# Filler matmuls in the tensor-engine program of the relational phase

A Trainium2 kernel in raw Bass, reviewed for correctness before it was run.

## The reference

~~~python
import numpy as np
import jax
import jax.numpy as jnp
def _softmax(x, axis=-1):
    return jax.nn.softmax(x, axis=axis)
def _gelu(x):
    return jax.nn.gelu(x, approximate=True)
def _silu(x):
    return jax.nn.silu(x)
def _sigmoid(x):
    return jax.nn.sigmoid(x)
def _layernorm(x, axis=-1, eps=1e-05):
    m = jnp.mean(x, axis=axis, keepdims=True)
    v = jnp.var(x, axis=axis, keepdims=True)
    return (x - m) / jnp.sqrt(v + eps)
def _scatter_add(tgt, idx, src, axis=0):
    return tgt.at[idx].add(src)
def _segment_sum(src, seg, n):
    return jax.ops.segment_sum(src, seg, n)
kernel_name = 'mk_adj_ffn_d2_adj_r2_3c74ca'
def setup_inputs(seed: int=0):
    np.random.seed(seed)
    _w = jnp.asarray
    def _rec_inputs():
        import jax
        import jax.numpy as jnp
        _gk = jax.random.key(seed)
        x = -0.0002928 + 1 * jax.random.normal(jax.random.fold_in(_gk, 1), (128, 64, 128), jnp.float32)
        _a = jax.random.bernoulli(jax.random.fold_in(_gk, 2), 0.125, (128, 64, 64))
        adj = _a.astype(jnp.int32)
        _nm = jnp.ones((128, 64), dtype=bool)
        nodemask = jnp.where(_nm, 1.0, 0.0).astype(jnp.float32)
        return (x, adj, nodemask)
    x, adj, nodemask = _rec_inputs()
    def _L0_gnn_setup():
        import jax, jax.numpy as jnp
        import numpy as np
        OUT = 128
        NUM_LAYERS = 3
        def _gru_cell(inp, h, w_ih, w_hh, b_ih, b_hh):
            gi = inp @ w_ih.T + b_ih
            gh = h @ w_hh.T + b_hh
            i_r, i_z, i_n = jnp.split(gi, 3, axis=-1)
            h_r, h_z, h_n = jnp.split(gh, 3, axis=-1)
            r = jax.nn.sigmoid(i_r + h_r)
            z = jax.nn.sigmoid(i_z + h_z)
            n = jnp.tanh(i_n + r * h_n)
            return (1.0 - z) * n + z * h
        key = jax.random.key(seed)
        ks = jax.random.split(key, 8)
        B, N, D = (32, 256, 128)
        x = jax.random.normal(ks[0], (B, N, D), dtype=jnp.float32)
        adj = jax.random.randint(ks[1], (B, N, N), 0, 2, dtype=jnp.int32)
        s = 1.0 / np.sqrt(OUT)
        weight = jax.random.uniform(ks[2], (NUM_LAYERS, OUT, OUT), jnp.float32, -s, s)
        w_ih = jax.random.uniform(ks[3], (3 * OUT, OUT), jnp.float32, -s, s)
        w_hh = jax.random.uniform(ks[4], (3 * OUT, OUT), jnp.float32, -s, s)
        b_ih = jax.random.uniform(ks[5], (3 * OUT,), jnp.float32, -s, s)
        b_hh = jax.random.uniform(ks[6], (3 * OUT,), jnp.float32, -s, s)
        return {'x': x, 'adj': adj, 'weight': weight, 'w_ih': w_ih, 'w_hh': w_hh, 'b_ih': b_ih, 'b_hh': b_hh}
    _L0_gnn_all = _L0_gnn_setup()
    _L0_gnn_in = {k: v for k, v in _L0_gnn_all.items() if k in ('weight', 'w_ih', 'w_hh', 'b_ih', 'b_hh')}
    del _L0_gnn_all
    def _L0_ffn_setup():
        import jax, jax.numpy as jnp
        import numpy as np
        B, S, D, H, E, K = (8, 4096, 128, 512, 8, 2)
        key = jax.random.key(seed)
        ks = jax.random.split(key, 7)
        s_in = 1.0 / np.sqrt(D)
        s_hid = 1.0 / np.sqrt(H)
        return {'x': jax.random.normal(ks[0], (B, S, D), dtype=jnp.float32), 'Wg': jax.random.uniform(ks[1], (E, D), jnp.float32, -s_in, s_in), 'bg': jax.random.uniform(ks[2], (E,), jnp.float32, -s_in, s_in), 'W1': jax.random.uniform(ks[3], (E, H, D), jnp.float32, -s_in, s_in), 'b1': jax.random.uniform(ks[4], (E, H), jnp.float32, -s_in, s_in), 'W2': jax.random.uniform(ks[5], (E, D, H), jnp.float32, -s_hid, s_hid), 'b2': jax.random.uniform(ks[6], (E, D), jnp.float32, -s_hid, s_hid)}
    _L0_ffn_all = _L0_ffn_setup()
    _L0_ffn_in = {k: v for k, v in _L0_ffn_all.items() if k in ('Wg', 'bg', 'W1', 'b1', 'W2', 'b2')}
    del _L0_ffn_all
    def _L1_gnn_setup():
        import jax, jax.numpy as jnp
        import numpy as np
        D_MODEL = 128
        NUM_REL = 40
        def _direction(x, W, Wg, b, bg, adj, rel_ids):
            h = x @ W.T
            g = h @ Wg.T
            vals = (h[:, :, None, :] + b) * jax.nn.sigmoid(g[:, :, None, :] + bg)
            onehot = (adj[..., None] == rel_ids).astype(h.dtype)
            return jnp.einsum('bnmr,bmrd->bnd', onehot, vals)
        key = jax.random.key(seed)
        ks = jax.random.split(key, 16)
        B, N, d = (2, 256, D_MODEL)
        s = 0.02
        inp = {'node': jax.random.normal(ks[0], (B, N, d), dtype=jnp.float32), 'node_mask': jnp.ones((B, N), dtype=jnp.float32), 'adj_mat': jax.random.randint(ks[1], (B, N, N), 0, 41, dtype=jnp.int32), 'W_fwd': jax.random.normal(ks[2], (d, d), dtype=jnp.float32) * s, 'W_bwd': jax.random.normal(ks[3], (d, d), dtype=jnp.float32) * s, 'W_loop': jax.random.normal(ks[4], (d, d), dtype=jnp.float32) * s, 'Wg_fwd': jax.random.normal(ks[5], (d, d), dtype=jnp.float32) * s, 'Wg_bwd': jax.random.normal(ks[6], (d, d), dtype=jnp.float32) * s, 'Wg_loop': jax.random.normal(ks[7], (d, d), dtype=jnp.float32) * s, 'b_fwd': jax.random.normal(ks[8], (NUM_REL - 1, d), dtype=jnp.float32) * s, 'b_bwd': jax.random.normal(ks[9], (NUM_REL - 1, d), dtype=jnp.float32) * s, 'b_loop': jax.random.normal(ks[10], (1, d), dtype=jnp.float32) * s, 'bg_fwd': jax.random.normal(ks[11], (NUM_REL - 1, d), dtype=jnp.float32) * s, 'bg_bwd': jax.random.normal(ks[12], (NUM_REL - 1, d), dtype=jnp.float32) * s, 'bg_loop': jax.random.normal(ks[13], (1, d), dtype=jnp.float32) * s}
        return inp
    _L1_gnn_all = _L1_gnn_setup()
    _L1_gnn_in = {k: v for k, v in _L1_gnn_all.items() if k in ('W_fwd', 'W_bwd', 'W_loop', 'Wg_fwd', 'Wg_bwd', 'Wg_loop', 'b_fwd', 'b_bwd', 'b_loop', 'bg_fwd', 'bg_bwd', 'bg_loop')}
    del _L1_gnn_all
    def _L1_ffn_setup():
        import jax, jax.numpy as jnp
        import numpy as np
        TOP_K = 2
        LN_EPS = 1e-05
        key = jax.random.key(seed)
        ks = jax.random.split(key, 8)
        B, S, D, E, H = (16, 512, 128, 8, 512)
        x = jax.random.normal(ks[0], (B, S, D), dtype=jnp.float32)
        Wr = jax.random.normal(ks[1], (D, E), dtype=jnp.float32) * 0.1
        br = jnp.zeros((E,), dtype=jnp.float32)
        ln_g = jnp.ones((E, D), dtype=jnp.float32)
        ln_b = jnp.zeros((E, D), dtype=jnp.float32)
        W1 = jax.random.normal(ks[2], (E, D, H), dtype=jnp.float32) * (1.0 / np.sqrt(D))
        b1 = jnp.zeros((E, H), dtype=jnp.float32)
        W2 = jax.random.normal(ks[3], (E, H, D), dtype=jnp.float32) * (1.0 / np.sqrt(H))
        b2 = jnp.zeros((E, D), dtype=jnp.float32)
        return {'x': x, 'Wr': Wr, 'br': br, 'ln_g': ln_g, 'ln_b': ln_b, 'W1': W1, 'b1': b1, 'W2': W2, 'b2': b2}
    _L1_ffn_all = _L1_ffn_setup()
    _L1_ffn_in = {k: v for k, v in _L1_ffn_all.items() if k in ('Wr', 'br', 'ln_g', 'ln_b', 'W1', 'b1', 'W2', 'b2')}
    del _L1_ffn_all
    return {'x': x, 'adj': adj, 'nodemask': nodemask, 'L0_gnn_weight': _L0_gnn_in['weight'], 'L0_gnn_w_ih': _L0_gnn_in['w_ih'], 'L0_gnn_w_hh': _L0_gnn_in['w_hh'], 'L0_gnn_b_ih': _L0_gnn_in['b_ih'], 'L0_gnn_b_hh': _L0_gnn_in['b_hh'], 'L0_ffn_Wg': _L0_ffn_in['Wg'], 'L0_ffn_bg': _L0_ffn_in['bg'], 'L0_ffn_W1': _L0_ffn_in['W1'], 'L0_ffn_b1': _L0_ffn_in['b1'], 'L0_ffn_W2': _L0_ffn_in['W2'], 'L0_ffn_b2': _L0_ffn_in['b2'], 'L1_gnn_W_fwd': _L1_gnn_in['W_fwd'], 'L1_gnn_W_bwd': _L1_gnn_in['W_bwd'], 'L1_gnn_W_loop': _L1_gnn_in['W_loop'], 'L1_gnn_Wg_fwd': _L1_gnn_in['Wg_fwd'], 'L1_gnn_Wg_bwd': _L1_gnn_in['Wg_bwd'], 'L1_gnn_Wg_loop': _L1_gnn_in['Wg_loop'], 'L1_gnn_b_fwd': _L1_gnn_in['b_fwd'], 'L1_gnn_b_bwd': _L1_gnn_in['b_bwd'], 'L1_gnn_b_loop': _L1_gnn_in['b_loop'], 'L1_gnn_bg_fwd': _L1_gnn_in['bg_fwd'], 'L1_gnn_bg_bwd': _L1_gnn_in['bg_bwd'], 'L1_gnn_bg_loop': _L1_gnn_in['bg_loop'], 'L1_ffn_Wr': _L1_ffn_in['Wr'], 'L1_ffn_br': _L1_ffn_in['br'], 'L1_ffn_ln_g': _L1_ffn_in['ln_g'], 'L1_ffn_ln_b': _L1_ffn_in['ln_b'], 'L1_ffn_W1': _L1_ffn_in['W1'], 'L1_ffn_b1': _L1_ffn_in['b1'], 'L1_ffn_W2': _L1_ffn_in['W2'], 'L1_ffn_b2': _L1_ffn_in['b2']}
def reference(x, adj, nodemask, L0_gnn_weight, L0_gnn_w_ih, L0_gnn_w_hh, L0_gnn_b_ih, L0_gnn_b_hh, L0_ffn_Wg, L0_ffn_bg, L0_ffn_W1, L0_ffn_b1, L0_ffn_W2, L0_ffn_b2, L1_gnn_W_fwd, L1_gnn_W_bwd, L1_gnn_W_loop, L1_gnn_Wg_fwd, L1_gnn_Wg_bwd, L1_gnn_Wg_loop, L1_gnn_b_fwd, L1_gnn_b_bwd, L1_gnn_b_loop, L1_gnn_bg_fwd, L1_gnn_bg_bwd, L1_gnn_bg_loop, L1_ffn_Wr, L1_ffn_br, L1_ffn_ln_g, L1_ffn_ln_b, L1_ffn_W1, L1_ffn_b1, L1_ffn_W2, L1_ffn_b2):
    import jax
    import jax.numpy as jnp
    def _L0_gnn_ref(x, adj, weight, w_ih, w_hh, b_ih, b_hh):
        import jax, jax.numpy as jnp
        import numpy as np
        OUT = 128
        NUM_LAYERS = 3
        def _gru_cell(inp, h, w_ih, w_hh, b_ih, b_hh):
            gi = inp @ w_ih.T + b_ih
            gh = h @ w_hh.T + b_hh
            i_r, i_z, i_n = jnp.split(gi, 3, axis=-1)
            h_r, h_z, h_n = jnp.split(gh, 3, axis=-1)
            r = jax.nn.sigmoid(i_r + h_r)
            z = jax.nn.sigmoid(i_z + h_z)
            n = jnp.tanh(i_n + r * h_n)
            return (1.0 - z) * n + z * h
        A = (adj != 0).astype(x.dtype)
        h = x
        L = weight.shape[0]
        for i in range(L):
            m = jnp.einsum('bnd,de->bne', h, weight[i])
            aggr = jnp.einsum('bst,bsd->btd', A, m)
            h = _gru_cell(aggr, h, w_ih, w_hh, b_ih, b_hh)
        return h
    def _L0_ffn_ref(x, Wg, bg, W1, b1, W2, b2):
        import jax, jax.numpy as jnp
        import numpy as np
        B, S, D, H, E, K = (8, 4096, 128, 512, 8, 2)
        gate_scores = jnp.einsum('bsd,ed->bse', x, Wg) + bg
        topk_scores, topk_idx = jax.lax.top_k(gate_scores, K)
        topk_probs = jax.nn.softmax(topk_scores, axis=-1)
        combine = jnp.sum(topk_probs[..., None] * jax.nn.one_hot(topk_idx, E, dtype=x.dtype), axis=-2)
        out = jnp.zeros_like(x)
        for e in range(E):
            h = jax.nn.relu(jnp.einsum('bsd,hd->bsh', x, W1[e]) + b1[e])
            y = jnp.einsum('bsh,dh->bsd', h, W2[e]) + b2[e]
            out = out + combine[..., e:e + 1] * y
        return out
    def _L1_gnn_ref(node, node_mask, adj_mat, W_fwd, W_bwd, W_loop, Wg_fwd, Wg_bwd, Wg_loop, b_fwd, b_bwd, b_loop, bg_fwd, bg_bwd, bg_loop):
        import jax, jax.numpy as jnp
        import numpy as np
        D_MODEL = 128
        NUM_REL = 40
        def _direction(x, W, Wg, b, bg, adj, rel_ids):
            h = x @ W.T
            g = h @ Wg.T
            vals = (h[:, :, None, :] + b) * jax.nn.sigmoid(g[:, :, None, :] + bg)
            onehot = (adj[..., None] == rel_ids).astype(h.dtype)
            return jnp.einsum('bnmr,bmrd->bnd', onehot, vals)
        rels = jnp.arange(2, NUM_REL + 1, dtype=adj_mat.dtype)
        rel1 = jnp.array([1], dtype=adj_mat.dtype)
        adj_t = jnp.swapaxes(adj_mat, -1, -2)
        out = _direction(node, W_fwd, Wg_fwd, b_fwd, bg_fwd, adj_mat, rels)
        out = out + _direction(node, W_bwd, Wg_bwd, b_bwd, bg_bwd, adj_t, rels)
        out = out + _direction(node, W_loop, Wg_loop, b_loop, bg_loop, adj_t, rel1)
        return jax.nn.relu(out)
    def _L1_ffn_ref(x, Wr, br, ln_g, ln_b, W1, b1, W2, b2):
        import jax, jax.numpy as jnp
        import numpy as np
        TOP_K = 2
        LN_EPS = 1e-05
        B, S, D = x.shape
        N = B * S
        xt = x.reshape(N, D)
        logits = xt @ Wr + br
        probs = jax.nn.softmax(logits, axis=-1)
        top_p, top_idx = jax.lax.top_k(probs, TOP_K)
        weights = top_p / top_p.sum(axis=-1, keepdims=True)
        mu = xt.mean(axis=-1, keepdims=True)
        var = ((xt - mu) ** 2).mean(axis=-1, keepdims=True)
        xn = (xt - mu) * jax.lax.rsqrt(var + LN_EPS)
        xe = xn[None, :, :] * ln_g[:, None, :] + ln_b[:, None, :]
        h = jax.nn.gelu(jnp.einsum('end,edh->enh', xe, W1) + b1[:, None, :], approximate=False)
        y = jnp.einsum('enh,ehd->end', h, W2) + b2[:, None, :]
        y_tok = jnp.transpose(y, (1, 0, 2))
        sel = jnp.take_along_axis(y_tok, top_idx[:, :, None], axis=1)
        out = (weights[:, :, None] * sel).sum(axis=1)
        return out.reshape(B, S, D)
    x = x + _L0_gnn_ref(_layernorm(x, axis=-1), adj, L0_gnn_weight, L0_gnn_w_ih, L0_gnn_w_hh, L0_gnn_b_ih, L0_gnn_b_hh)
    x = x + _L0_ffn_ref(_layernorm(x, axis=-1), L0_ffn_Wg, L0_ffn_bg, L0_ffn_W1, L0_ffn_b1, L0_ffn_W2, L0_ffn_b2)
    x = x + _L1_gnn_ref(_layernorm(x, axis=-1), nodemask, adj, L1_gnn_W_fwd, L1_gnn_W_bwd, L1_gnn_W_loop, L1_gnn_Wg_fwd, L1_gnn_Wg_bwd, L1_gnn_Wg_loop, L1_gnn_b_fwd, L1_gnn_b_bwd, L1_gnn_b_loop, L1_gnn_bg_fwd, L1_gnn_bg_bwd, L1_gnn_bg_loop)
    x = x + _L1_ffn_ref(_layernorm(x, axis=-1), L1_ffn_Wr, L1_ffn_br, L1_ffn_ln_g, L1_ffn_ln_b, L1_ffn_W1, L1_ffn_b1, L1_ffn_W2, L1_ffn_b2)
    return x
_drawn_inputs = setup_inputs
def setup_inputs(seed=0):
    import zlib
    import numpy as np
    out = dict(_drawn_inputs(seed))
    spreads = {'L1_ffn_br': (0.0, 0.1),
     'L1_ffn_ln_g': (1.0, 0.2),
     'L1_ffn_ln_b': (0.0, 0.1),
     'L1_ffn_b1': (0.0, 0.1),
     'L1_ffn_b2': (0.0, 0.1)}
    factors = {'L1_gnn_Wg_loop': 2.772, 'L1_gnn_bg_loop': 4.938}
    for name, (base, spread) in spreads.items():
        noise = np.random.default_rng([zlib.crc32(name.encode()), seed]).standard_normal(out[name].shape)
        drawn = base * np.exp(spread * noise) if base else spread * noise
        out[name] = jnp.asarray(drawn.astype(out[name].dtype))
    for name, factor in factors.items():
        out[name] = (out[name] * factor).astype(out[name].dtype)
    return out
~~~

## The kernel before

This version passed the check below.

Parts that the change does not touch are left out, as marked.

~~~python
import math
from contextlib import ExitStack
import concourse.bass as bass
from concourse import mybir
F32 = mybir.dt.float32
F16 = mybir.dt.float16
I32 = mybir.dt.int32
ALU = mybir.AluOpType
ACT = mybir.ActivationFunctionType
AX_X = mybir.AxisListType.X
P = 128
NODES = 64
E = 8
HID = 512
CH = HID // P
LAYERS = 3
QUAD = 4
GT = 4
GW = GT * P
BLK = 512
HALF = BLK // 2
RING = 3
ROW = 2 * P + 8
EARLY = 5 * RING
CARRY = 4
RELS = 39
AS = 16.0
WS = 64.0
PS = AS * WS
EPS = 1e-5
BIG = 3.0e38
# ... lines 32 to 40 left out
def program(nc, ins, out):
    TOK = ins["x"].shape[0] * NODES
    NT = TOK // P
    NG = NT // GT
    FULL = (2 * TOK - E * (BLK - 1)) // BLK // RING * RING
    HALVES = (2 * TOK - FULL * BLK + E * (HALF - 1)) // HALF
    HALVES += -HALVES % (2 * RING)
    NBLK = FULL + HALVES // 2
# ... lines 49 to 51 left out
    with ExitStack() as ctx:
        def sb(name, shape, dt, c=ctx):
            return c.enter_context(nc.sbuf_tensor(name, shape, dt))
        CAP = TOK + BLK
        DUMP = E * CAP
        slots = [nc.dram_tensor(f"slots{m}", [DUMP + BLK, ROW // 2], I32).ap() for m in range(2)]
        kept = [nc.dram_tensor(f"kept{m}", [P, 2 * E * HID], F16).ap() for m in range(2)]
        second = nc.dram_tensor("second", [P, 2 * E * HID], F16).ap()
        results = [nc.dram_tensor(f"results{m}", [2 * TOK, P], F32).ap() for m in range(2)]
        X = sb("X", [P, NT, P], F32)
        ADJ = sb("ADJ", [P, NT, NODES], I32)
        MASK = sb("MASK", [P, NT, P], F16)
        W1 = sb("W1", [P, 2, E * HID], F16)
        W2 = sb("W2", [P, 2, E * CH * P], F16)
        EMPTY = W1[:, 0, 0:GT * ROW].rearrange("p (r c) -> p r c", r=GT)
        ROWS32 = sb("ROWS", [P, NT, ROW // 2], I32)
        ROWS = ROWS32[:, :, :].bitcast(F16)
        ident = sb("ident", [P, P], F16)
        identf = sb("identf", [P, P], F32)
        before = sb("before", [P, P], F16)
# ... lines 72 to 76 left out
        WHH = sb("WHH", [P, 2, 3 * P], F16)
        WIH = sb("WIH", [P, LAYERS, 2, 3 * P], F16)
# ... lines 79 to 87 left out
        WREL = sb("WREL", [P, 3, 2, 2 * P], F16)
        WGATE = sb("WGATE", [P, 2, 2, E], F16)
        VT = sb("VT", [P, 112], F32)
# ... lines 91 to 93 left out
        S = sb("S", [P, NT, E], F32)
# ... lines 95 to 101 left out
        NV = C_B2 + 2 * E
        psum = ctx.enter_context(nc.psum_tensor("psum", [P, 8, 512], F32))
        banks = [psum[:, i, :] for i in range(8)]
        sent = [[ctx.enter_context(nc.semaphore(f"sent{m}_{part}")) for part in ("early", "late")] for m in range(2)]
        stored = [[ctx.enter_context(nc.semaphore(f"stored{m}_{j}")) for j in range(RING)] for m in range(2)]
# ... lines 107 to 113 left out
def phase(nc, *parts):
    had = list(nc.free_semaphores)
    with ExitStack() as keep:
        over = keep.enter_context(nc.semaphore("over"))
        block = keep.enter_context(nc.Block(no_gpsimd_drain=True))
        for n, (run, *args) in enumerate(parts):
            if n:
                hand_over(block, over)
            run(nc, block, keep, over, *args)
    used = sorted(had[:had.index(nc.free_semaphores[0])])
    with nc.Block(no_gpsimd_drain=True) as block:
        @block.gpsimd
        def _(pool):
# ... lines 127 to 152 left out
def passes(pe, out, lhs, rhs, start, stop):
    pe.matmul(out, lhs(0), rhs(0), start=start, stop=False, skip_group_check=True)
    pe.matmul(out, lhs(0), rhs(1), start=False, stop=False, skip_group_check=True)
    return pe.matmul(out, lhs(1), rhs(0), start=False, stop=stop, skip_group_check=True)
def part_norm(dve, k, x_of, st, mv, sems, n, var=None):
    stats_done, aggr_done, var_done = sems[0:3]
# ... lines 159 to 179 left out
def opening(nc, block, keep, over, ins, k):
    X, ADJ, MASK, ROWS, NG, NT, NBLK = (k[n] for n in ("X", "ADJ", "MASK", "ROWS", "NG", "NT", "NBLK"))
    banks, VT, ident, identf = k["banks"], k["VT"], k["ident"], k["identf"]
    W = (k["W1"], k["W2"])
    PARTS, WIDE, LOADS = 4, E * HID // 4, 4
    with ExitStack() as ctx:
        def sb(name, shape):
            return [ctx.enter_context(nc.sbuf_tensor(f"n_{name}{p}", shape, F32)) for p in range(2)]
        def one(name, shape, dt=F32):
            return ctx.enter_context(nc.sbuf_tensor("n_" + name, shape, dt))
        def sem(name):
            return keep.enter_context(nc.semaphore("n_" + name))
# ... lines 192 to 195 left out
        V = free[:, 0:P]
        SM = free[:, P:16 * P].rearrange("p (n d) -> p n d", d=P)
        ST = free[:, 16 * P:28 * P].rearrange("p (n d) -> p n d", d=P)
        prod = k["W2"][:, :, :].rearrange("p s n -> p (s n)").bitcast(F32)[:, 0:18 * P].rearrange("p (n d) -> p n d", n=6)
        EMPTY = k["EMPTY"]
# ... lines 201 to 209 left out
        NSMALL = 16 * 23
# ... lines 211 to 246 left out
        def _(pool):
            pool.memset(EMPTY[:, :, :], 0.0).then_inc(consts_0, 1)
            pool.memset(ident[:, :], 0.0).then_inc(consts_0, 1)
            pool.memset(identf[:, :], 0.0).then_inc(consts_0, 1)
            pool.memset(k["before"][:, :], 0.0).then_inc(consts_0, 1)
# ... lines 252 to 256 left out
            pool.memset(EMPTY[:, :, 2 * P + 6:2 * P + 8].bitcast(F32), -1.0).then_inc(empty_set, 1)
            for m in (ident, identf):
                pool.affine_select(out=m[:, :], in_=m[:, :], compare_op=ALU.not_equal, fill=1.0, base=0,
                                   pattern=[[-1, P]], channel_multiplier=1).then_inc(consts, 1)
# ... lines 261 to 265 left out
            pool.iota(k["pages"][:, :], pattern=[[1, NBLK]], base=0, channel_multiplier=0,
                      allow_small_or_imprecise_dtypes=True)
            pool.iota(k["marks"][:, :], pattern=[[BLK, NT * P // BLK]], base=0, channel_multiplier=0,
                      allow_small_or_imprecise_dtypes=True)
            pool.iota(k["region"][:, :], pattern=[[k["CAP"], E]], base=0, channel_multiplier=0,
                      allow_small_or_imprecise_dtypes=True)
            pool.iota(k["ROWS32"][:, :, P:P + 1].bitcast(F32), pattern=[[1, NT], [1, 1]], base=NT * P,
                      channel_multiplier=NT, allow_small_or_imprecise_dtypes=True)
            for g in range(NG):
                root(pool, k, mv[g % 2], rstd[g % 2], lns, g + 1)
# ... lines 276 to 279 left out
        def _(pe):
# ... lines 281 to 287 left out
            for l in range(LAYERS):
                pe.matmul(banks[l][:, 0:3 * P], ST[:, 6 + l, :], flat(ST[:, 0:3, :]),
                          start=True, stop=True).then_inc(small_ps, 1)
            pe.wait_ge(small_sb, 7)
            for n in range(3):
                pe.matmul(banks[n][:, 0:P], SM[:, 9 + n, :], ST[:, 9 + n, :], start=True, stop=True)
                pe.transpose(banks[n][:, P:2 * P], SM[:, 9 + n, :], identf[:, :]).then_inc(small_ps, 1)
            pe.wait_ge(small_sb, 13)
            for i in range(2 * PARTS):
                for s in range(2):
                    pe.wait_ge((w_hi, w_lo)[s], i + 1)
                    wait_from(pe, w_sb, 2 * i + s - 7)
                    for n in range(8):
                        t = pe.transpose(banks[(2 * i + s) % 8][:, n * 64:(n + 1) * 64].bitcast(F16),
                                         piece(SPL[:, s, :], i)[:, n * P:(n + 1) * P], ident[:, :])
                    t.then_inc(w_ps, 1)
        @block.scalar
# ... lines 305 to 354 left out
        def _(dve):
# ... lines 356 to 391 left out
            def small_relations():
                dve.wait_ge(small_sb, 13)
                for n in range(3):
                    i = split(k["WREL"][:, n, 0, :], k["WREL"][:, n, 1, :], prod[:, 3 + n, 0:2 * P], WS)
                i.then_inc(small_done, 1)
            def fine(i):
# ... lines 398 to 427 left out
class Route:
    def __init__(self, nc, ctx, keep, k, tag, T, room=None):
        def sb(name, shape, dt=F32):
            return ctx.enter_context(nc.sbuf_tensor(tag + "_" + name, shape, dt))
        def sem(name):
            return keep.enter_context(nc.semaphore(tag + "_" + name))
# ... lines 434 to 487 left out
def rank(pe, k, R, b, T, bank):
    pe.wait_ge(R.picked, b + 1)
    o = ranks_of(bank, T)
    pe.matmul(o[:, 0:T, :], k["before"][:, :], R.both[:, 0:T, :], start=True, stop=False, skip_group_check=True)
    for t in range(T):
        i = pe.matmul(o[:, t + 1:T + 1, :], k["ones"][:, :], R.both[:, t:t + 1, :].to_broadcast([P, T - t, E]),
                      start=False, stop=t == T - 1, skip_group_check=True)
    i.then_inc(R.ranked, 1)
def place(dve, k, R, b, t0, T, bank):
# ... lines 497 to 513 left out
class Blocks:
    def __init__(self, nc, ctx, keep, k, tag, room=None):
        def sb(name, shape):
            return ctx.enter_context(nc.sbuf_tensor(tag + "_" + name, shape, F32))
        N, M = max(EARLY, k["HALVES"]), k["NT"] * P // BLK
# ... lines 519 to 525 left out
        self.chain = keep.enter_context(nc.semaphore(tag + "_blocks"))
        self.links = 0
def whole_blocks(dve, k, B, more, op):
    link = linked(dve, B)
    M = k["NT"] * P // BLK
# ... lines 531 to 585 left out
def late_table(dve, k, B, done):
    link = linked(dve, B)
    taken, M = k["taken"], k["NT"] * P // BLK
    FULL, HALVES = k["FULL"], k["HALVES"]
# ... lines 590 to 607 left out
def gated_graph(nc, block, keep, over, ins, k, sent):
    X, MASK, ROWS, WHH, WIH, ADJ, S = (k[n] for n in ("X", "MASK", "ROWS", "WHH", "WIH", "ADJ", "S"))
    W2, VT, WGATE, NT = (k[n] for n in ("W2", "VT", "WGATE", "NT"))
    ident, gru_b, banks = k["ident"], k["gru_b"], k["banks"]
    QUADS = k["NG"] // QUAD
    PER = LAYERS * QUAD
    T = QUAD * GT
    LAST = PER * QUADS
    SEND0, SENDS = 9, 3
    PIECES = 8
    with ExitStack() as ctx:
        def sb(name, shape, dt):
            return ctx.enter_context(nc.sbuf_tensor(name, shape, dt))
        def sem(name):
            return keep.enter_context(nc.semaphore("a_" + name))
        four, two = range(QUAD), range(2)
        H = [sb(f"a_H{p}", [P, GW], F32) for p in four]
        hT_room = [sb(f"a_hT{p}", [P, 2, GW], F16) for p in range(QUAD + 1)]
        R, Z, Y = ([sb(f"a_{n}{j}", [P, GW], F32) for j in two] for n in ("R", "Z", "Y"))
        TT = [sb(f"a_TT{j}", [P, GW], F32) for j in two]
# ... lines 628 to 654 left out
        Q = Route(nc, ctx, keep, k, "q", T, spare[:, 0:n_q])
        B = Blocks(nc, ctx, keep, k, "q", spare[:, n_q:])
        raw = [spare[:, (4 + j) * HID:(5 + j) * HID] for j in four]
        cut = [sb(f"a_cut{j}", [P, 2, HID], F16)[:, :, :] for j in two]
        N_PIECE = 2 * E
        AG, TR, EB, SC = banks[0:4]
        TRh = TR[:, :].bitcast(F16).rearrange("p (s n) -> p s n", s=2)
        BR, BZ, BH, BN = banks[4:8]
        SB = [SC, EB]
        BIAS = SC[:, 256:256 + E * CH]
        FLAG = SC[:, 320:320 + PIECES]
# ... lines 666 to 717 left out
        def _(pe):
            def h_part(bank, n, it, p, c):
                return passes(pe, bank[:, :], lambda s: WHH[:, s, c * P:(c + 1) * P], lambda s: hT(it, p)[:, s, :],
                              True, c == 2)
            def agg_part(bank, l, j, c):
                return passes(pe, bank[:, :], lambda s: WIH[:, l, s, c * P:(c + 1) * P], lambda s: agg[j][:, s, :],
                              c == 2, True)
            def aggregate(m, it, l, p):
                wait_from(pe, agg_lo, m)
                if l:
                    pe.wait_ge(tok_sb, 2 * QUAD * it + QUAD * (l - 1) + p + 1)
                for q in range(GT):
                    t = GT * (QUAD * it + p) + q
                    for s in range(2):
                        h = tok[p][:, s, q, :] if l else tile_of(ROWS, t)[:, s * P:(s + 1) * P]
                        i = pe.matmul(AG[:, q * P:(q + 1) * P], h, tile_of(MASK, t),
                                      start=(q == 0 and s == 0), stop=(s == 1), skip_group_check=True)
                i.then_inc(agg_ps, 1)
            def turn_over(m, it, l, p):
# ... lines 737 to 739 left out
                for s in range(2):
                    for q in range(GT):
                        i = pe.transpose(TRh[:, s, q * P:(q + 1) * P], hT(it, p)[:, s, q * P:(q + 1) * P], ident[:, :])
                i.then_inc(tok_ps, 1)
            def start(g):
                wait_from(pe, begun, g)
                for q in range(GT):
                    for s in range(2):
                        i = pe.matmul(TR[:, q * P:(q + 1) * P], tile_of(ROWS, GT * g + q)[:, s * P:(s + 1) * P],
                                      ident[:, :], start=(q == 0 and s == 0), stop=(s == 1), skip_group_check=True)
                i.then_inc(start_ps, 1)
            def end(it, p):
# ... lines 752 to 755 left out
                for q in range(GT):
                    for s in range(2):
                        i = pe.matmul(EB[:, q * P:(q + 1) * P], hT(it, p)[:, s, q * P:(q + 1) * P], ident[:, :],
                                      start=(q == 0 and s == 0), stop=(s == 1), skip_group_check=True)
                i.then_inc(end_ps, 1)
            def late_turn(p):
# ... lines 762 to 764 left out
                for s in range(2):
                    for q in range(GT):
                        i = pe.transpose(TRh[:, s, q * P:(q + 1) * P],
                                         tile_of(ROWS, GT * g + q)[:, s * P:(s + 1) * P], ident[:, :])
                i.then_inc(late_ps, 1)
            def scores(g):
# ... lines 771 to 783 left out
                for q in range(GT):
                    i = passes(pe, SB[g % 2][:, q * E:(q + 1) * E], lambda s: xT[g % 2][:, s, q * P:(q + 1) * P],
                               lambda s: WGATE[:, 0, s, :], q == 0, True)
                i.then_inc(s_ps, 1)
            def router(it, s):
                if 4 <= s < 4 + QUAD:
                    scores(QUAD * it + s - 4)
                if s == SEND0:
                    rank(pe, k, Q, it, T, SC)
            def biases(m):
                for i in pieces_at(m):
# ... lines 795 to 797 left out
                    for c in range(CH):
                        t = pe.matmul(BIAS[:, i * CH + c:i * CH + c + 1], raw[i % 4][:, c * P:(c + 1) * P],
                                      VT[:, k["C_LNB"] + i:k["C_LNB"] + i + 1], start=True, stop=True)
                    t.then_inc(b_ps, 1)
                if m == PIECES + 1:
                    pe.wait_ge(flagged, 1)
                    pe.matmul(FLAG, k["ones"][:, :], above[:, :], start=True, stop=True).then_inc(total, 1)
            def gates(n):
                return n // PER, n % PER // QUAD, n % QUAD
# ... lines 807 to 946 left out
        def _(dve):
# ... lines 948 to 1024 left out
            def router(it, s):
# ... lines 1026 to 1041 left out
                if s == SEND0:
                    place(dve, k, Q, it, T * it, T, SC)
                if s == SEND0 + 1 and it == QUADS - 2:
                    dve.wait_ge(Q.placed, it + 1)
# ... lines 1046 to 1100 left out
            second_choice(dve, k, Q, T)
            place(dve, k, Q, QUADS - 1, T * (QUADS - 1), T, SC)
        @block.gpsimd
        def _(pool):
# ... lines 1105 to 1130 left out
def experts(nc, block, keep, over, k, tag, func, b1_col, b2_col, m, sent, first):
    W1, W2, VT, owner, banks, identf = (k[n] for n in ("W1", "W2", "VT", "owner", "banks", "identf"))
    NBLK, NT, start_row, end_row, owned = (k[n] for n in ("NBLK", "NT", "start_row", "end_row", "owned"))
    FULL = k["FULL"]
    slots = k["slots"][m]
    x_rows = slots.bitcast(F16)
    N_EARLY, N_ALL = 2 * (NT - QUAD * GT), 2 * NT
    with ExitStack() as ctx:
        def sb(name, shape, dt):
            return ctx.enter_context(nc.sbuf_tensor("e" + tag + name, shape, dt))
        def sem(name):
            return keep.enter_context(nc.semaphore("e" + tag + name))
# ... lines 1143 to 1151 left out
        B = Blocks(nc, ctx, keep, k, "e" + tag, ys[0][:, :])
# ... lines 1153 to 1159 left out
        HB = banks[0:4]
        YT, YB = banks[4:6], banks[6:8]
        yT = [sb(f"yT{v}", [P, BLK], F32) for v in range(2)]
        LOOPS = (FULL // RING - 2) // 2
# ... lines 1164 to 1232 left out
        def _(pool):
# ... lines 1234 to 1238 left out
            for b in range(NBLK):
                pool.wait_ge(y_sb, b + 1)
                for q in range(GT):
                    pool.indirect_dma_start(
                        out=k["results"][m],
                        out_offset=bass.IndirectOffsetOnAxis(ap=home[:, GT * b + q:GT * b + q + 1], axis=0),
                        in_=ys[b % RING][:, q * P:(q + 1) * P], in_offset=None, bounds_check=2 * NT * P - 1,
                        oob_is_err=False).then_inc(y_stored[b % RING], 16)
            for j in ring:
                pool.wait_ge(y_stored[j], 16 * GT * (NBLK // RING))
        @block.tensor
        def _(pe):
            def who(b):
                return [owner_of(pe, at) for at, cols in parts(b)]
            def up_c(b, j, es, i, c):
# ... lines 1254 to 1256 left out
                for h, (e, (at, cols)) in enumerate(zip(es, parts(b))):
                    t = passes(pe, HB[c][:, cols], lambda s: W1[:, s, bass.ds(e * HID + c * P, P)],
                               lambda s: turned_rows(b, j, h)[:, s, :], h == 0, True)
                t.then_inc(h_ps, 1)
            def down_c(b, j, v, es, c):
# ... lines 1262 to 1387 left out
BATCHES = [(g, 2) for g in range(0, 16, 2)]
ROUTED = 4
SPLIT = 6
# ... lines 1391 to 1403 left out
def relational(nc, block, keep, over, ins, k, sent):
    X, MASK, ADJ, ROWS, WREL, WGATE, S = (k[n] for n in ("X", "MASK", "ADJ", "ROWS", "WREL", "WGATE", "S"))
    ident, banks, NG, NT = k["ident"], k["banks"], k["NG"], k["NT"]
    with ExitStack() as ctx:
        def sb(name, shape, dt):
            return ctx.enter_context(nc.sbuf_tensor("c_" + name, shape, dt))
        def sem(name):
            return keep.enter_context(nc.semaphore("c_" + name))
        two = range(2)
        G = [sb(f"G{p}", [P, 2, GT, P], F32) for p in two]
# ... lines 1414 to 1426 left out
        T = 2 * GT
        Q = Route(nc, ctx, keep, k, "v", T)
        B = Blocks(nc, ctx, keep, k, "v")
        back = sem("weights_back")
        AC, AT = sb("AC", [P, GT, P], F16), sb("AT", [P, GT, P], F16)
        HG = sb("HG", [P, GT, 2, 2, P], F32)
        BB = sb("BB", [P, 2, 2, P], F32)
        SUM = sb("SUM", [P, 2, 2, P], F32)
        SIG = sb("SIG", [P, 2, P], F32)
        VG = SIG
        VS = sb("VS", [P, 2, 2, P], F16)
        HOT = sb("HOT", [P, 2, P], F16)
        RV = sb("RV", [P, RELS], F32)
        relrows = nc.dram_tensor("relrows", [RELS, 4 * P], F32).ap()
# ... lines 1441 to 1450 left out
        (rv_set, rows_packed, g_zero, g_clip, g_ps, g_at, g_hg_ps, g_hg, g_bias, g_sum, g_sig, g_val, g_hi, g_ops,
         g_used) = (sem("g_" + n) for n in ("rv", "packed", "zero", "clip", "ps", "at", "hgps", "hg", "bias", "sum",
                                            "sig", "val", "hi", "ops", "used"))
        V, RL, TA, TBk, SC, GB = banks[0:2], banks[2:4], banks[4], banks[5], banks[6], banks[7]
        halves = lambda b: b[:, :].bitcast(F16).rearrange("p (s n) -> p s n", s=2)
        TAh, TBh = halves(TA), halves(TBk)
# ... lines 1457 to 1462 left out
        SENDS = relational_sends(NG)
# ... lines 1464 to 1480 left out
                pool.tensor_tensor(rstd[s % 4][:, lo:hi], var[s % 2][:, lo:hi], k["mhalf"][:, lo:hi], ALU.pow)\
                    .then_inc(rooted, 1)
            def sends(n, m):
                for i in range(n, m):
                    for b, (g, groups) in enumerate(BATCHES):
                        if i == 2 * GT * g:
                            pool.wait_ge(Q.placed, b + 1)
                    send(pool, k, k["slots"][1], sent, i)
            def step(s):
                n, m = sum(SENDS[0:s]), sum(SENDS[0:s + 1])
                if 3 <= s < SPLIT:
                    pool.wait_ge(var_a, s + 1)
                    root_of(s, 0, GT)
                    ahead = min(n + 2, m)
                    sends(n, ahead)
                    pool.wait_ge(var_c, s - 2)
                    root_of(s, GT, 3 * GT)
                    sends(ahead, m)
                else:
                    roots(s)
                    sends(n, m)
            steps(pool, step)
        @block.sync
        def _(sp):
            def weights(i):
                n, part = i // 4, slice(i % 4 * E * HID // 2, (i % 4 + 1) * E * HID // 2)
                w = (k["W1"], k["W2"])[n]
                sp.dma_start(w[:, :, :].rearrange("p s n -> p (s n)")[:, part], k["kept"][n][:, part]).then_inc(back, 16)
            for g in two:
                fetch(sp, k, 0, g, G[g], gathered[g])
            for n, name in enumerate(("b_fwd", "bg_fwd", "b_bwd", "bg_bwd")):
                sp.dma_start(relrows[:, n * P:(n + 1) * P], ins["L1_gnn_" + name]).then_inc(rows_packed, 16)
            sp.wait_ge(rows_packed, 64)
            for g in range(NG):
                if g + 2 < NG:
                    sp.wait_ge(full, g + 1)
                    fetch(sp, k, 0, g + 2, G[g % 2], gathered[g % 2])
                if 2 <= g < 10:
                    weights(g - 2)
                with if_general(sp):
                    def rel(r):
                        wait_from(sp, g_used, (g * RELS + r) * GT)
                        sp.dma_start(BB[:, :, :, :].rearrange("p a b c -> p (a b c)"),
                                     relrows[bass.ds(r, 1), :].to_broadcast([P, 4 * P])).then_inc(g_bias, 16)
                    turns(sp, RELS, rel)
            sp.wait_ge(back, 128)
        @block.tensor
        def _(pe):
            def turn_over(dst, src):
                for s in range(2):
                    for q in range(GT):
                        i = pe.transpose(dst[:, s, q * P:(q + 1) * P], src[:, s, q, :], ident[:, :])
                return i
            def turn_a(g, p):
                pe.wait_ge(lo_a, g + 1)
                turn_over(TAh, tok_a[p]).then_inc(a_ps, 1)
            def values(g, p, v):
                pe.wait_ge(a_sb, g + 1)
                for q in range(2 * v, 2 * v + 2):
                    if q % 2 == 0:
                        wait_from(pe, val_sb, 2 * g + v - 1)
                    o = Vv[v][:, q % 2, :, :].rearrange("p s d -> p (s d)")
                    for s in range(2):
                        pe.matmul(o, k["ones16"][0:1, :], k["relbias"][:, s, :], start=(q % 2 == 0 and s == 0),
                                  stop=False, skip_group_check=True)
                    i = passes(pe, o, lambda s: xT_a[p][:, s, q * P:(q + 1) * P], lambda s: WREL[:, 0, s, :],
                               False, True)
                    if q % 2:
                        i.then_inc(v_ps, 1)
            def neighbours(g, p):
                pe.wait_ge(v_lo, g + 1)
                wait_from(pe, rel_sb, g - 1)
                for q in range(GT):
                    for s in range(2):
                        i = pe.matmul(RL[p][:, q * P:(q + 1) * P], tile_of(MASK, GT * g + q), vs[:, s, q, :],
                                      start=(q == 0 and s == 0), stop=True, skip_group_check=True)
                general(g, p)
                pe.matmul(GB[:, 0:E], ident[:, :], WGATE[:, 1, 0, :], start=True, stop=True)\
                    .then_inc(rel_ps, 1)
            def general(g, p):
                with if_general(pe):
                    pe.wait_ge(g_clip, g + 1)
                    for q in range(GT):
                        i = pe.transpose(GBh[:, q * P:(q + 1) * P], AC[:, q, :], ident[:, :])
                    i.then_inc(g_ps, 1)
                    pe.wait_ge(g_at, g + 1)
                    for q in range(GT):
                        wait_from(pe, g_hg, GT * g + q)
                        passes(pe, GB[:, :].rearrange("p (a b) -> p a b", a=2),
                               lambda s: xT_a[p][:, s, q * P:(q + 1) * P],
                               lambda s: WREL[:, 1:3, s, :], True, True).then_inc(g_hg_ps, 1)
                    def rel(r):
                        for q in range(GT):
                            pe.wait_ge(g_ops, (g * RELS + r) * GT + q + 1)
                            for d in two:
                                for s in two:
                                    i = pe.matmul(RL[p][:, q * P:(q + 1) * P], HOT[:, d, :], VS[:, s, d, :],
                                                  start=False, stop=True, skip_group_check=True)
                            i.then_inc(g_used, 1)
                    turns(pe, RELS, rel)
            def turn_b(g):
                pe.wait_ge(lo_c, g + 1)
                wait_from(pe, b_sb, g)
                for s in range(2):
                    for q in range(GT):
                        i = pe.transpose(TBh[:, s, q * P:(q + 1) * P],
                                         tile_of(ROWS, GT * g + q)[:, s * P:(s + 1) * P], ident[:, :])
                i.then_inc(b_ps, 1)
            def scores(g):
                pe.wait_ge(b_sb, g + 1)
                wait_from(pe, score, g)
                for q in range(GT):
                    i = passes(pe, SC[:, q * E:(q + 1) * E], lambda s: xT_b[:, s, q * P:(q + 1) * P],
                               lambda s: WGATE[:, 1, s, :], q == 0, True)
                i.then_inc(score_ps, 1)
            def step(s):
                if 0 <= s - 1 < NG:
                    turn_a(s - 1, (s - 1) % 2)
                if 0 <= s - 4 < NG:
                    turn_b(s - 4)
                if 0 <= s - 1 < NG:
                    values(s - 1, (s - 1) % 2, 0)
                if 0 <= s - 4 < NG:
                    scores(s - 4)
                if 0 <= s - 1 < NG:
                    values(s - 1, (s - 1) % 2, 1)
                if 0 <= s - 2 < NG:
                    neighbours(s - 2, s % 2)
                b, g, n = chosen_at(s)
                if n:
                    rank(pe, k, Q, b, n * GT, GB)
            steps(pe, step)
        @block.scalar
        def _(act):
            def relu(g, p):
                act.wait_ge(rel_ps, g + 1)
                wait_from(act, x_rel, g)
                act.activation(flat(rl[:, :, :]), RL[p][:, :], ACT.Relu, scale=1 / WS).then_inc(rel_sb, 1)
            def sig(g, p):
                for v in two:
                    act.wait_ge(v_ps, 2 * g + v + 1)
                    act.activation(sg[p][:, 2 * v:2 * v + 2, :], Vv[v][:, :, 1, :], ACT.Sigmoid, scale=1 / PS)\
                        .then_inc(sg_sb, 1)
            def normed(out, g, scale, shift):
                for q in range(GT):
                    i = act.activation(out[:, q, :], tile_of(X, GT * g + q), ACT.Identity, bias=shift[:, q:q + 1],
                                       scale=scale[:, q:q + 1])
                return i
            def norms_a(g, p):
                act.wait_ge(shifted_a, g + 1)
                normed(norm_a[p], g, rstd[g % 4], shift_a[p]).then_inc(norm_as, 1)
                act.wait_ge(norm_as, g + 1)
                act.activation(flat(tok_a[p][:, 0, :, :]), flat(norm_a[p][:, :, :]), ACT.Copy, scale=AS)\
                    .then_inc(hi_a, 1)
            def norms_c(g, p):
                act.wait_ge(shifted_c, g + 1)
                normed(norm_c, g, rstd[(g + 3) % 4][:, GT:2 * GT], shift_c[p]).then_inc(norm_cs, 1)
                act.wait_ge(norm_cs, g + 1)
                act.activation(tiles_of(ROWS, GT * g, GT)[:, :, 0:P], norm_c[:, :, :], ACT.Copy, scale=AS)\
                    .then_inc(hi_c, 1)
            def v_his(g, p):
                act.wait_ge(val_sb, 2 * g + 2)
                wait_from(act, rel_ps, g)
                act.activation(flat(vs[:, 0, :, :]), flat(val[p][:, :, :]), ACT.Copy).then_inc(v_hi, 1)
            def turned_a(g, p):
                act.wait_ge(a_ps, g + 1)
                act.activation(flat(xT_a[p][:, :, :]), flat(TAh), ACT.Copy).then_inc(a_sb, 1)
            def general(g, p):
                with if_general(act):
                    def rel(r):
                        for q in range(GT):
                            act.wait_ge(g_sum, (g * RELS + r) * GT + q + 1)
                            act.activation(SIG[:, :, :], SUM[:, :, 1, :], ACT.Sigmoid).then_inc(g_sig, 1)
                    turns(act, RELS, rel)
            def turned_b(g):
                act.wait_ge(b_ps, g + 1)
                wait_from(act, score_ps, g)
                act.activation(flat(xT_b[:, :, :]), flat(TBh), ACT.Copy).then_inc(b_sb, 1)
            def step(s):
                if 0 <= s - 1 < NG:
                    turned_a(s - 1, (s - 1) % 2)
                if 0 <= s - 4 < NG:
                    turned_b(s - 4)
                if s < SPLIT:
                    norms_a(s, s % 2)
                if 0 <= s - 2 < NG:
                    v_his(s - 2, s % 2)
                if SPLIT <= s < NG:
                    norms_a(s, s % 2)
                if 0 <= s - 3 < NG:
                    norms_c(s - 3, (s - 3) % 2)
                b, g, n = chosen_at(s)
                if n:
                    weigh(act, k, Q, b, GT * g, GT * n)
                if 0 <= s - 1 < NG:
                    sig(s - 1, (s - 1) % 2)
                if 0 <= s - 2 < NG:
                    general(s - 2, s % 2)
                    relu(s - 2, s % 2)
            steps(act, step)
        @block.vector
        def _(dve):
            def moments(g, st, mv, stats_done, aggr_done):
                dve.memset(k["hold"][:, :], 0.0)
                for q in range(GT):
                    i = dve.bn_stats(st[:, q, :], xs_of(g)(q))
                i.then_inc(stats_done, 1)
                dve.wait_ge(stats_done, g + 1)
                dve.memset(k["hold"][:, :], 0.0)
                for q in range(GT):
                    i = dve.bn_aggr(mv[:, q, :], st[:, q, :])
                i.then_inc(aggr_done, 1)
                dve.wait_ge(aggr_done, g + 1)
            def mixture(g, p):
                dve.wait_ge(gathered[p], 16 * (g - p) + 32)
                mix(dve, k, G[p], GT * g, half, full, g + 1)
                moments(g, st[0][p], mv[0][p], stats_a, aggr_a)
                dve.tensor_scalar(var[p][:, 0:GT], mv[0][p][:, :, 1], EPS, None, ALU.add).then_inc(var_a, 1)
            def shifts_a(g, p):
                dve.wait_ge(rooted, rooted_by(g - 1) + 1)
                dve.scalar_tensor_tensor(out=shift_a[p][:, :], in0=mv[0][p][:, :, 0], scalar=-1.0,
                                         in1=rstd[g % 4][:, 0:GT], op0=ALU.mult, op1=ALU.mult).then_inc(shifted_a, 1)
            def shifts_c(g, p):
                once, twice = rstd[(g + 3) % 4][:, 2 * GT:], rstd[(g + 3) % 4][:, GT:2 * GT]
                dve.wait_ge(rooted, rooted_by(g + 3))
                dve.tensor_tensor(back_c[:, :], var[1 - p][:, GT:2 * GT], twice, ALU.mult).then_inc(spread_c, 1)
                dve.scalar_tensor_tensor(out=shift_c[p][:, :], in0=mv[1][p][:, :, 0], scalar=-1.0,
                                         in1=twice, op0=ALU.mult, op1=ALU.mult).then_inc(shifted_c, 1)
                dve.wait_ge(spread_c, g + 1)
                dve.tensor_tensor(once, once, back_c[:, :], ALU.mult)
            def values(g, p):
                for v in two:
                    dve.wait_ge(sg_sb, 2 * g + v + 1)
                    dve.scalar_tensor_tensor(out=val[p][:, 2 * v:2 * v + 2, :], in0=Vv[v][:, :, 0, :], scalar=1 / AS,
                                             in1=sg[p][:, 2 * v:2 * v + 2, :], op0=ALU.mult, op1=ALU.mult)\
                        .then_inc(val_sb, 1)
            def sums(g, p):
                xg = flat(tiles_of(X, GT * g, GT))
                dve.wait_ge(rel_sb, g + 1)
                dve.tensor_tensor(xg, xg, flat(rl[:, :, :]), ALU.add).then_inc(x_rel, 1)
                dve.wait_ge(x_rel, g + 1)
                moments(g, st[1][p], mv[1][p], stats_c, aggr_c)
# ... lines 1723 to 1774 left out
            def scores(g):
                dve.wait_ge(score_ps, g + 1)
                sg4 = tiles_of(S, GT * g, GT)
                dve.tensor_tensor(sg4, SC[:, 0:GT * E].rearrange("p (q e) -> p q e", e=E),
                                  rstd[(g + 3) % 4][:, 2 * GT:].rearrange("p (q o) -> p q o", o=1).to_broadcast([P, GT, E]),
                                  ALU.mult).then_inc(unscaled, 1)
# ... lines 1781 to 1827 left out
def combine(nc, k):
    NG, X = k["NG"], k["X"]
    RG = 4
    with ExitStack() as ctx:
        def sem(name):
            return ctx.enter_context(nc.semaphore("d_" + name))
        G = [ctx.enter_context(nc.sbuf_tensor(f"d_G{p}", [P, 2, GT, P], F32)) for p in range(RG)]
        fetched = [sem(f"fetched{p}") for p in range(RG)]
        half, full, stored = sem("half"), sem("full"), sem("stored")
        block = ctx.enter_context(nc.Block(no_gpsimd_drain=True))
        @block.sync
        def _(sp):
# ... lines 1840 to 1858 left out
_UNUSED = ("nodemask",)
def kernel(**inputs):
# ... lines 1861 to 1863 left out
    from concourse.bass_utils import run_bass_kernel_spmd as _run
    nc = _bacc.Bacc("TRN2", target_bir_lowering=False, num_devices=1)
    arrays, args = {}, {}
    for name in inputs:
# ... lines 1868 to 1871 left out
        args[name] = nc.dram_tensor(f"in_{name}_dram", a.shape, _mybir.dt.from_np(a.dtype), kind="ExternalInput").ap()
    shape = inputs["x"].shape
    out = nc.dram_tensor("out_dram", shape, _mybir.dt.from_np(_np.dtype("float32")), kind="ExternalOutput").ap()
# ... lines 1875 to 1878 left out
~~~

## The change

The relational phase leaves the tensor engine idle between short bursts while the vector and scalar engines normalise, split and gate. An idle array falls back to half its clock. The change adds a helper, `stir`, that issues small fp16 matmuls of the identity against the relation weights into an unused part of the score bank. Forty are issued before the first step and 21 at fixed points of each step, so the array stays busy and the real matmuls run at full clock.

~~~diff
--- before.py
+++ after.py
@@ -1592,19 +1592,28 @@
                 for q in range(GT):
                     i = passes(pe, SC[:, q * E:(q + 1) * E], lambda s: xT_b[:, s, q * P:(q + 1) * P],
                                lambda s: WGATE[:, 1, s, :], q == 0, True)
                 i.then_inc(score_ps, 1)
+            def stir(n):
+                for i in range(n):
+                    pe.matmul(SC[:, 256:512], ident[:, :], k["WREL"][:, 0, 0, :], start=False, stop=True,
+                              skip_group_check=True)
+            stir(40)
             def step(s):
+                stir(6)
                 if 0 <= s - 1 < NG:
                     turn_a(s - 1, (s - 1) % 2)
+                stir(5)
                 if 0 <= s - 4 < NG:
                     turn_b(s - 4)
+                stir(2)
                 if 0 <= s - 1 < NG:
                     values(s - 1, (s - 1) % 2, 0)
                 if 0 <= s - 4 < NG:
                     scores(s - 4)
                 if 0 <= s - 1 < NG:
                     values(s - 1, (s - 1) % 2, 1)
+                stir(8)
                 if 0 <= s - 2 < NG:
                     neighbours(s - 2, s % 2)
                 b, g, n = chosen_at(s)
                 if n:
~~~

## The check

The check is the build for the chip, then a run in the instruction-level simulator with its race detector on. The run must end, and the outputs must be finite and agree with the reference within bounds. The ways it can end:

A. it passes
B. a data race: two accesses to the same memory (SBUF, PSUM or DRAM) that nothing orders, a PSUM bank conflict among them
C. a semaphore race: a wait that different increments can meet, or an increment or clear that is not ordered with a wait and can change what the wait sees
D. deadlock or hang: instructions wait on each other for ever, whether the build finds the cycle, the simulator stops, or the run times out
E. NaN or inf turns up in an output or on the way
F. wrong values: finite, but they differ from the reference by more than the check allows
G. a read of memory that was never written or still holds another tile's data, or an access out of bounds
H. the build refuses the kernel: no space, an operand or instruction that the hardware rules do not allow, or a check of the builder such as low-precision accumulation
I. the chip stops the program with an error

## The review, before the run

**Shapes and dtypes.** `SC[:, 256:512]` is 128x256 fp32 and stays inside one bank. `ident` is 128x128 fp16, and `WREL[:, 0, 0, :]` is 128x256 fp16. This is safe.

**Operands.** `ident` and `WREL` are written in `opening` and only read in the code shown here. `values` already reads both halves of `WREL[:, 0]`. This is safe.

**Numerics.** Columns 256 to 511 of `SC` have no visible reader in this phase. `scores` opens its group with `start` at `q == 0`, which clears the written-bits of bank 6. The next `stir` then overwrites, and later ones add. No `stir` falls inside the group, and `start=False` clears nothing, so the scores in columns 0 to 31 survive. The first forty may add to bytes left in bank 6 by earlier phases. Those should be finite fp32, and nobody reads the sum.

**Semaphores and deadlock.** `stir` waits on nothing and increments nothing. All counts are unchanged, so no new wait cycle can form.

**First forty.** They run before any wait of this phase, whereas `turn_a` used to wait for `lo_a` first. They rely on `hand_over` or the block end to finish earlier readers of bank 6, such as those of `YB` in `experts`. That code is not shown. SBUF is reused across phases, so a full barrier is likely.

**Bank 6 during the steps (least trust).** `SC` is `banks[6]`. The tensor engine writes scores to columns 0 to 31 and signals `score_ps`. The vector engine then reads `SC[:, 0:GT * E]` in its own `scores(g)`.

Before the change, the tensor engine's next write to this bank was `scores(g + 1)`, guarded by `wait_from(pe, score, g)`. That kept the two engines apart on the whole bank. `stir` has no such guard.

Take step s with g = s - 4. The order on the tensor engine is `scores(s - 4)`, `values(s - 1, ..., 1)`, `stir(8)`, `neighbours(s - 2)`. The only new wait before `stir(8)` is in `values`: `val_sb` must reach 2(s-1)+1-1 = 2(s-1). That is met when the vector engine has finished both halves of `values(s - 2)`.

This does not show that the score read is over:
- The tensor engine's `scores(s - 4)` itself follows `values(s - 1, ..., 0)`, which waits for `val_sb` to reach 2(s-2)+1.
- The vector engine therefore passes the first half of `values(s - 2)` before `score_ps` can rise.
- The second half follows directly in the same loop, so its read of `SC` comes after both increments.

No edge runs from that read to `stir(8)`. For the last groups `values` no longer runs, so even that wait is gone. The `stir(6)`, `stir(5)` and `stir(2)` of the next step also precede the `score` wait.

With NG = 16, this happens for 16 groups. Eight matmuls of 256 columns take about 0.9 µs warm and 1.7 µs cold, right where the score read is due. Simultaneous access is plausible as well as unordered.

The columns are disjoint, so no byte is shared. The Trainium skill's PSUM page says that is not enough: a tensor-engine write and a vector read in the same bank and 32-partition quadrant collide even at different columns. Both accesses here cover all 128 partitions, hence all four quadrants.

Elsewhere the visible code guards by bank. `values` waits on `val_sb` before it refills `V`, `neighbours` waits on `rel_sb` for `RL`, and the ranks go to `GB` rather than to spare columns of `SC`. A detector that works by bank reports this. One that compares only bytes lets it pass.

**Other banks.** `TA`, `TBk`, `V`, `RL` and `GB` keep their old guards, and `stir` does not touch them.

Chances: A 24, B 70, C 1, D 1, E 1, F 1, G 1, H 1, I 0.

Forecast: B

## The result

The version failed with a data race.

~~~text
PsumBankConflict: PSUM bank conflict (core 0): DVE READ(psum) and the earlier PE WRITE(psum) both use PSUM bank 6, partitions 0-31, and nothing orders them: the earlier instruction is PE instruction #3826 and engine DVE is only synchronized with PE instructions through #3808. Two engines may not access one 2048-byte PSUM bank within the same 32-partition quadrant at the same time, reads included and whether or not their bytes overlap (here partitions 0-127 on PE and 0-127 on DVE): the bank is one single-ported RAM per partition and the hardware does not arbitrate. On trn2 the NEFF runs to completion and NRT reports TRAINIUM_NC_ERROR_TYPE_PSUM_COLLISION (NRT_EXEC_COMPLETED_WITH_ERR, code 1004), a colliding read can return corrupted data and a colliding Activation or DVE write is mostly dropped; measured for every pairing of a PE write, an Activation read or write and a DVE read or write in one block, clean across quadrants and across banks. Order the two with a semaphore wait, or put them on different banks. (neuron-cc's scheduler fences such pairs, in a pass concourse does not run; Tile serializes the accesses to each PSUM bank.)
Prior Instruction I-16866 :  PE Matmult out=[dt.float32@psum_set+3328:[[4096, 128], [1, 256]]] in=[dt.float16@WREL_set:[[1536, 128], [1, 256]], dt.float16@ident_set:[[128, 128], [1, 128]]] start_tensor_calc=False stop_tensor_calc=True tile_size=(128, 128) tile_position=(0, 0) 
Current Instruction I-21204 : DVE TensorTensor wait:S[c_score_ps]>=1 out=[dt.float32@S_set:[[512, 128], [1, 32]]] in=[dt.float32@psum_set+3072:[[4096, 128], [1, 32]], dt.float32@c_rs3_set+8:[[12, 128], [1, 4], [0, 8]]] op=AluOpType.mult  update:S[c_unscaled]++1
~~~

## The repair

A later version passed the same check. Against the failing version:

~~~diff
--- before.py
+++ after.py
@@ -1587,39 +1587,39 @@
                                          tile_of(ROWS, GT * g + q)[:, s * P:(s + 1) * P], ident[:, :])
                 i.then_inc(b_ps, 1)
             def scores(g):
                 pe.wait_ge(b_sb, g + 1)
                 wait_from(pe, score, g)
                 for q in range(GT):
                     i = passes(pe, SC[:, q * E:(q + 1) * E], lambda s: xT_b[:, s, q * P:(q + 1) * P],
                                lambda s: WGATE[:, 1, s, :], q == 0, True)
                 i.then_inc(score_ps, 1)
-            def stir(n):
+            def stir(bank, n):
                 for i in range(n):
-                    pe.matmul(SC[:, 256:512], ident[:, :], k["WREL"][:, 0, 0, :], start=False, stop=True,
+                    pe.matmul(bank[:, 0:256], ident[:, :], k["WREL"][:, 0, 0, :], start=True, stop=True,
                               skip_group_check=True)
-            stir(40)
+            stir(TA, 40)
             def step(s):
-                stir(6)
+                stir(TA, 6)
                 if 0 <= s - 1 < NG:
                     turn_a(s - 1, (s - 1) % 2)
-                stir(5)
+                stir(TBk, 5)
                 if 0 <= s - 4 < NG:
                     turn_b(s - 4)
-                stir(2)
                 if 0 <= s - 1 < NG:
                     values(s - 1, (s - 1) % 2, 0)
                 if 0 <= s - 4 < NG:
                     scores(s - 4)
                 if 0 <= s - 1 < NG:
                     values(s - 1, (s - 1) % 2, 1)
-                stir(8)
                 if 0 <= s - 2 < NG:
+                    wait_from(pe, rel_sb, s - 3)
+                    stir(RL[s % 2], 8)
                     neighbours(s - 2, s % 2)
                 b, g, n = chosen_at(s)
                 if n:
                     rank(pe, k, Q, b, n * GT, GB)
             steps(pe, step)
         @block.scalar
         def _(act):
             def relu(g, p):
                 act.wait_ge(rel_ps, g + 1)
~~~

## Why

**The fault.** `stir` wrote `SC[:, 256:512]`, and `SC` is `banks[6]`. That is the bank from which the vector engine reads the scores in `dve.tensor_tensor(sg4, SC[:, 0:GT * E]...`. The helper neither waits nor signals. In the version before, the tensor engine's next write to that bank was `scores(g + 1)`, behind the line `wait_from(pe, score, g)`, which in that call waits for g + 1.

**The message fits the code.**
- A bank holds 512 fp32 values, so `psum_set+3072` is column 0 of bank 6 and `psum_set+3328` is column 256. The prior instruction, with `WREL_set` and `ident_set` as inputs, is a `stir` matmul.
- The current instruction waits on `S[c_score_ps]>=1`. It is therefore the vector engine's `scores(0)`, and the tensor engine's `scores(0)` runs at s = 4.
- The last matmul of `scores(0)` carries the increment, so the vector engine is ordered behind the tensor engine through it. That makes it #3808.
- After it come `values(3, 1, 1)`, with two query tiles of two bias matmuls and three passes each (10 matmuls), and then `stir(8)`. #3808 + 10 + 8 is #3826, the last matmul of `stir(8)`. This holds if the numbers count matmuls and not waits, which the message does not state.

`values` waits there only for `a_sb` and for `val_sb` to reach 2·3 + 1 - 1 = 6. The vector engine makes that increment before its score read, so it does not show that the read is over. The columns are disjoint and no byte is shared, but the checker works by bank and 32-partition quadrant.

**The repair.** The lines that remove the fault take every `stir` off `SC`. It is a cure, because in the steps each new target is a bank whose last visible reader in this phase the tensor engine has already waited for.
- `stir(TA, 6)`: `turned_a` is the visible reader of `TA`. `values` of the previous step waited for its `a_sb`. The next real use, `turn_a`, follows on the same engine and rewrites the whole bank.
- `stir(TBk, 5)`: `scores` of the previous step waited for `b_sb`, after which `turned_b` no longer reads the bank. `turn_b` then rewrites it.
- `stir(RL[s % 2], 8)`: the new `wait_from(pe, rel_sb, s - 3)` is the wait that `neighbours(s - 2)` already makes as `g - 1`, brought forward. It covers `relu(s - 4)`, the previous reader of that half of the ring. `neighbours` then opens with `start` and overwrites.

Dropping `stir(2)` removes two more writes to bank 6 in each step. The change to `start=True` does not order anything. It makes the filler overwrite instead of add, and no run shows that it was needed. The column range 0 to 255 has nothing to do with the race either.

**Not settled.** The message names one pair. Whether the first forty, or the `stir(6)`, `stir(5)` and `stir(2)` of later steps, were also unordered with a read of bank 6 depends on lines that are left out, among them the calls of `phase`, the producers of `v_lo`, `lo_a`, `lo_c` and `Q.picked`, and the order of the vector engine's step. The repair moves or drops all of them at once, so it does not separate them.

## On a chip

It can do harm on a chip. The Trainium skill's page "PSUM — Partial Sum Buffer" states, from trn2 measurements, that a tensor-engine write and a vector-engine read meeting in one bank and quadrant raise a collision error (status 1004) and can spoil the read, even at disjoint columns. Whether these two accesses would meet in time on a chip was not run; the code merely leaves it open.

## The review in hindsight

The review was right, and for the reason the tool gave. The deciding step was to ask what stands between the vector engine's read of `SC` and `stir(8)`. It did not stop at finding a wait there. It worked out that `val_sb` reaching 2(s-1) is met before the score read, and concluded "No edge runs from that read to `stir(8)`." The count from #3808 to #3826 lands in that same `stir(8)`.

It also refused the disjoint columns as a defence and cited the bank-and-quadrant rule, which is how the tool words its complaint.

One point is looser. It added that `stir(6)`, `stir(5)` and `stir(2)` of the next step "also precede the `score` wait". That is true, but they also come after the `v_lo` wait in `neighbours`, as long as `neighbours` still runs, and in part after the `lo_a` wait in `turn_a` and the `lo_c` wait in `turn_b`. The review did not ask whether those waits order them behind the read. The forecast did not depend on it.

## What to carry to other kernels

When a change adds writes to spare columns of a PSUM bank, treat the whole bank and its 32-partition quadrants as the shared object, not the columns. For each added write, find the last access of that bank by another engine and the wait that proves it over, and check that the other engine's next access waits for the write; a wait that lies between them is no proof if its increment comes before the access in the other engine's program. For filler work, check at least that the issuing engine has already waited for the bank's last reader, that no accumulation group is open in the bank, and that the bank's next real use overwrites it.
